# A change to a kernel

A Trainium2 kernel in Tile for eight cores. Each change is traced through the code before it is run; then its result is given, and at the end why.

## The reference

~~~python
import numpy as np
import jax
import jax.numpy as jnp
def _softmax(x, axis=-1):
    return jax.nn.softmax(x, axis=axis)
def _gelu(x):
    return jax.nn.gelu(x, approximate=True)
def _silu(x):
    return jax.nn.silu(x)
def _sigmoid(x):
    return jax.nn.sigmoid(x)
def _layernorm(x, axis=-1, eps=1e-5):
    m = jnp.mean(x, axis=axis, keepdims=True)
    v = jnp.var(x, axis=axis, keepdims=True)
    return (x - m) / jnp.sqrt(v + eps)
def _scatter_add(tgt, idx, src, axis=0):
    return tgt.at[idx].add(src)
def _segment_sum(src, seg, n):
    return jax.ops.segment_sum(src, seg, n)
kernel_name = 'mk_conv_preact_d2_conv_nchw256_49dd4a'
def setup_float32(seed: int = 0):
    np.random.seed(seed)
    _w = jnp.asarray
    def _rec_inputs():
        import jax
        import jax.numpy as jnp
        _gk = jax.random.key(0)
        x = -0.0002023 + 1 * jax.random.normal(jax.random.fold_in(_gk, 1), (8, 256, 56, 56), jnp.float32)
        return x
    x = _rec_inputs()
    def _L0_conv_setup():
        import jax, jax.numpy as jnp
        import numpy as np
        KH, KW = (3, 3)
        PAD = 1
        STRIDE = 1
        IN_CH, OUT_CH = (256, 256)
        SPARSITY = 0.9
        key = jax.random.key(0)
        kx, kw, km = jax.random.split(key, 3)
        x = jax.random.normal(kx, (8, IN_CH, 56, 56), dtype=jnp.float32)
        in_feats = IN_CH * KH * KW
        w_dense = jax.random.normal(kw, (OUT_CH, in_feats), dtype=jnp.float32) * 0.05
        mask = (jax.random.uniform(km, (OUT_CH, in_feats)) > SPARSITY).astype(jnp.float32)
        weight = w_dense * mask
        return {'x': x, 'weight': weight}
    _L0_conv_all = _L0_conv_setup()
    _L0_conv_in = {k: v for k, v in _L0_conv_all.items() if k in ('weight', )}
    del _L0_conv_all
    def _L1_conv_setup():
        import jax, jax.numpy as jnp
        from jax import lax
        import numpy as np
        WS = 4
        DIM = 8
        HEADS = 32
        TOT = 256
        CIN = 256
        COUT = 256
        NS = 1
        BN_EPS = 1e-05
        def _avg_pool5(x):
            s = lax.reduce_window(x, 0.0, lax.add, (1, 1, 5, 5), (1, 1, 1, 1), [(0, 0), (0, 0), (2, 2), (2, 2)])
            return s / 25.0
        key = jax.random.key(0)
        k0, k1, k2 = jax.random.split(key, 3)
        B, H, W = (4, 192, 192)
        x = jax.random.normal(k0, (B, CIN, H, W), jnp.float32)
        qkv_w = jax.random.normal(k1, (3 * TOT, CIN), jnp.float32) * 0.02
        proj_w = jax.random.normal(k2, (COUT, TOT * (1 + NS)), jnp.float32) * 0.02
        bn_gamma = jnp.ones((COUT,), jnp.float32)
        bn_beta = jnp.zeros((COUT,), jnp.float32)
        bn_mean = jnp.zeros((COUT,), jnp.float32)
        bn_var = jnp.ones((COUT,), jnp.float32)
        return {'x': x, 'qkv_w': qkv_w, 'proj_w': proj_w, 'bn_gamma': bn_gamma, 'bn_beta': bn_beta, 'bn_mean': bn_mean, 'bn_var': bn_var}
    _L1_conv_all = _L1_conv_setup()
    _L1_conv_in = {k: v for k, v in _L1_conv_all.items() if k in ('qkv_w', 'proj_w', 'bn_gamma', 'bn_beta', 'bn_mean', 'bn_var', )}
    del _L1_conv_all
    return {
        "x": x,
        "L0_conv_weight": _L0_conv_in["weight"],
        "L1_conv_qkv_w": _L1_conv_in["qkv_w"],
        "L1_conv_proj_w": _L1_conv_in["proj_w"],
        "L1_conv_bn_gamma": _L1_conv_in["bn_gamma"],
        "L1_conv_bn_beta": _L1_conv_in["bn_beta"],
        "L1_conv_bn_mean": _L1_conv_in["bn_mean"],
        "L1_conv_bn_var": _L1_conv_in["bn_var"],
    }
def reference_float32(x, L0_conv_weight, L1_conv_qkv_w, L1_conv_proj_w, L1_conv_bn_gamma, L1_conv_bn_beta, L1_conv_bn_mean, L1_conv_bn_var):
    import jax
    import jax.numpy as jnp
    def _L0_conv_ref(x, weight):
        import jax, jax.numpy as jnp
        import numpy as np
        KH, KW = (3, 3)
        PAD = 1
        STRIDE = 1
        IN_CH, OUT_CH = (256, 256)
        SPARSITY = 0.9
        patches = jax.lax.conv_general_dilated_patches(x, filter_shape=(KH, KW), window_strides=(STRIDE, STRIDE), padding=((PAD, PAD), (PAD, PAD)))
        B, F, Ho, Wo = patches.shape
        out = jnp.einsum('of,bfp->bop', weight, patches.reshape(B, F, Ho * Wo))
        return out.reshape(B, weight.shape[0], Ho, Wo)
    def _L1_conv_ref(x, qkv_w, proj_w, bn_gamma, bn_beta, bn_mean, bn_var):
        import jax, jax.numpy as jnp
        from jax import lax
        import numpy as np
        WS = 4
        DIM = 8
        HEADS = 32
        TOT = 256
        CIN = 256
        COUT = 256
        NS = 1
        BN_EPS = 1e-05
        def _avg_pool5(x):
            s = lax.reduce_window(x, 0.0, lax.add, (1, 1, 5, 5), (1, 1, 1, 1), [(0, 0), (0, 0), (2, 2), (2, 2)])
            return s / 25.0
        B, C, H, W = x.shape
        ws = WS
        Hn, Wn = (H // ws, W // ws)
        xw = x.reshape(B, C, Hn, ws, Wn, ws).transpose(0, 2, 4, 1, 3, 5)
        xw = xw.reshape(-1, C, ws, ws)
        N = xw.shape[0]
        qkv = jnp.einsum('nchw,oc->nohw', xw, qkv_w)
        pooled = _avg_pool5(qkv)
        msq = jnp.concatenate([qkv, pooled], axis=1)
        msq = msq.reshape(N, -1, 3 * DIM, ws * ws).transpose(0, 1, 3, 2)
        q = jax.nn.relu(msq[..., :DIM])
        k = jax.nn.relu(msq[..., DIM:2 * DIM])
        v = msq[..., 2 * DIM:]
        v = jnp.pad(v, ((0, 0), (0, 0), (0, 0), (0, 1)), constant_values=1.0)
        kv = jnp.einsum('ngld,nglm->ngdm', k, v)
        out = jnp.einsum('ngld,ngdm->nglm', q, kv)
        out = out[..., :-1] / (out[..., -1:] + 1e-15)
        out = out.transpose(0, 1, 3, 2).reshape(N, -1, ws, ws)
        Cw = out.shape[1]
        out = out.reshape(B, Hn, Wn, Cw, ws, ws).transpose(0, 3, 1, 4, 2, 5)
        out = out.reshape(B, Cw, H, W)
        y = jnp.einsum('nchw,oc->nohw', out, proj_w)
        inv = bn_gamma / jnp.sqrt(bn_var + BN_EPS)
        y = y * inv[None, :, None, None] + (bn_beta - bn_mean * inv)[None, :, None, None]
        return y
    def _gn(v, G=32, eps=1e-5):
        B_, C_, H_, W_ = v.shape
        g = v.reshape(B_, G, C_ // G, H_, W_)
        m = jnp.mean(g, axis=(2, 3, 4), keepdims=True)
        s = jnp.var(g, axis=(2, 3, 4), keepdims=True)
        return ((g - m) / jnp.sqrt(s + eps)).reshape(v.shape)
    def _ln_c(v, eps=1e-6):
        m = jnp.mean(v, axis=1, keepdims=True)
        s = jnp.var(v, axis=1, keepdims=True)
        return (v - m) / jnp.sqrt(s + eps)
    def _ln_t(v, eps=1e-5):
        m = jnp.mean(v, axis=-1, keepdims=True)
        s = jnp.var(v, axis=-1, keepdims=True)
        return (v - m) / jnp.sqrt(s + eps)
    def _to_tokens(v):
        B_, C_, H_, W_ = v.shape
        return v.reshape(B_, C_, H_ * W_).transpose(0, 2, 1)
    def _from_tokens(t, like):
        B_, C_, H_, W_ = like.shape
        return t.transpose(0, 2, 1).reshape(B_, C_, H_, W_)
    x = x + _L0_conv_ref(_gn(x), L0_conv_weight)
    x = x + _L1_conv_ref(_gn(x), L1_conv_qkv_w, L1_conv_proj_w, L1_conv_bn_gamma, L1_conv_bn_beta, L1_conv_bn_mean, L1_conv_bn_var)
    return x
_drawn_inputs = setup_float32
def setup_float32(seed=0):
    import zlib
    import numpy as np
    out = dict(_drawn_inputs(seed))
    spreads = {'L1_conv_bn_gamma': (1.0, 0.6),
     'L1_conv_bn_beta': (0.0, 0.1),
     'L1_conv_bn_mean': (0.0, 0.1),
     'L1_conv_bn_var': (1.0, 0.6)}
    factors = {}
    for name, (base, spread) in spreads.items():
        noise = np.random.default_rng([zlib.crc32(name.encode()), seed]).standard_normal(out[name].shape)
        drawn = base * np.exp(spread * noise) if base else spread * noise
        out[name] = jnp.asarray(drawn.astype(out[name].dtype))
    for name, factor in factors.items():
        out[name] = (out[name] * factor).astype(out[name].dtype)
    return out
def setup_inputs():
    return {k: jnp.asarray(v).astype(jnp.bfloat16) for k, v in setup_float32(0).items()}
def reference(**inputs):
    out = reference_float32(**{k: v.astype(jnp.float32) for k, v in inputs.items()})
    return jax.tree.map(lambda v: v.astype(jnp.bfloat16), out)
~~~

## The kernel

This version passes the check below.

~~~python
import numpy as np
import ml_dtypes
from concourse import mybir, bass
from concourse.libnrt import PhysicalAddress, logical_to_physical_core_id
import concourse.replica_groups as rg
BF = mybir.dt.bfloat16
F32 = mybir.dt.float32
A = mybir.AluOpType
AF = mybir.ActivationFunctionType
ET = mybir.EngineType
NCORE = 8
TOK = 3136
H = 56
NW = 196
def input_shard_spec():
    return {"x": (("core_a", "core_b", "hbm"), None, None, None)}
def _consts():
    p = np.arange(128)
    win, i, j = p // 16, (p // 4) % 4, p % 4
    same = win[:, None] == win[None, :]
    near = (abs(i[:, None] - i[None, :]) <= 2) & (abs(j[:, None] - j[None, :]) <= 2)
    ident = np.eye(128)
    pool = (same & near) * 0.04
    h4 = (p % 32) // 8
    hm = (h4[:, None] == (np.arange(32) // 8)[None, :]) * 1.0
    h16 = p // 8
    e = np.zeros((128, 2, 32))
    for gg in range(2):
        e[p, gg, gg * 16 + h16] = 1.0
    sel = np.zeros((128, 2, 2, 2, 128))
    for s in range(2):
        for gg in range(2):
            for hf in range(2):
                sel[32 * (2 * s + hf) + 16 * gg + h16, s, gg, hf, p] = 1.0
    ind = (win[:, None] == np.arange(8)[None, :]) * 1.0
    bf = np.concatenate([ident / 2, ident / 2, ident / 2, -ident / 2, ident, pool, hm, e.reshape(128, -1), sel.reshape(128, -1), ind, -ident], 1)
    gmat = (p[:, None] // 8 == p[None, :] // 8) / 8.0
    part = np.concatenate([gmat * (3 / 7), gmat / TOK], 1)
    eps = np.tile(np.array([1e-5, 1e-15]), (128, 1))
    f32 = np.concatenate([gmat, eps, part], 1)
    return bf.astype(ml_dtypes.bfloat16), f32.astype(np.float32)
def kernel(tc, ins, outs):
    nc = tc.nc
    V, S, G, T = nc.vector, nc.scalar, nc.gpsimd, nc.tensor
    PSUM = bass.MemoryType.PSUM
    cb_np, cf_np = _consts()
    cb_d = nc.inline_tensor(cb_np, name="cb")
    cf_d = nc.inline_tensor(cf_np, name="cf")
    zero_d = nc.inline_tensor(np.zeros((1, 4096), ml_dtypes.bfloat16), name="zeros")
    out_v = outs[0].rearrange("b (t p) h w -> p b t (h w)", p=128)
    vfix = float(0.04 / np.float32(ml_dtypes.bfloat16(0.04)))
    CH = 256
    chunks = [(2784, 128, 2816, 2912)] + [(t, CH, t, t + CH) for t in range(0, 2816, CH)] + [(2880, CH, 2912, 3136)]
    nch = len(chunks)
    groups = [(0, 8), (8, 16), (16, 24), (24, 32), (32, 39), (39, 44), (44, 51), (51, 56)]
    send_at = [max(k for k, c in enumerate(chunks) if c[2] < 224 * -(-b // 4) and c[3] > 224 * (a // 4)) for a, b in groups]
    with tc.tile_pool(name="const", bufs=1) as cp, tc.tile_pool(name="xn", bufs=2) as xp:
        rcv = [cp.tile([128, 7, 2, (b - a) * 56], BF, name=f"rcv{k}") for k, (a, b) in enumerate(groups)]
        osb = [cp.tile([128, 2, (b - a) * 56], BF, name=f"osb{k}") for k, (a, b) in enumerate(groups)]
        shared = [t[:] for t in rcv]
        S.add_instruction(mybir.InstLoadActFuncSet(act_func_set_id=6, name=nc.get_next_instruction_name(), engine=ET.Activation, ins=[], outs=[]))
        cb = cp.tile([128, cb_np.shape[1]], BF, name="cbt")
        cf = cp.tile([128, cf_np.shape[1]], F32, name="cft")
        half2, halfpm = cb[:, 0:256], cb[:, 256:512]
        ident, IP = cb[:, 512:640], cb[:, 512:768]
        Pm = cb[:, 640:768]
        hm = cb[:, 768:800]
        Em = cb[:, 800:864].rearrange("p (g m) -> p g m", g=2)
        Sel = cb[:, 864:1888].rearrange("p (s g h m) -> p s g h m", s=2, g=2, h=2)
        ind = cb[:, 1888:1896]
        nident = cb[:, 1896:2024]
        gmat, gpart, gsum = cf[:, 0:128], cf[:, 130:258], cf[:, 258:386]
        eps_gn, eps_den = cf[:, 128:129], cf[:, 129:130]
        qkvT = cp.tile([128, 2, 768], BF, name="qkvT")
        projT = cp.tile([128, 4, 256], BF, name="projT")
        bias = cp.tile([128, 2], F32, name="bias")
        nbias = cp.tile([128, 2], F32, name="nbias")
        x1w = cp.tile([128, 2, TOK], BF, name="x1w")
        vbd = [cp.tile([128, 2, 4, 512], BF, name=f"vbd{i}") for i in range(2)]
        qbd_all = cp.tile([128, 2, 4, 4, CH], BF, name="qbd")
        qbd = [qbd_all[:, i] for i in range(2)]
        flat = [t[:].rearrange("p a b c -> p (a b c)") for t in rcv]
        vin = [flat[h].rearrange("p (j r t) -> p j r t", j=4, r=56) for h in range(2)]
        eo = [flat[2 + h][:, 0:3360].rearrange("p (e r t) -> p e r t", e=2, r=56) for h in range(2)]
        with (
            tc.tile_pool(name="p1", bufs=1) as p1,
            tc.tile_pool(name="ptmp", bufs=3) as ptmp,
            tc.tile_pool(name="ps", bufs=2, space=PSUM) as ps,
            tc.tile_pool(name="pm", bufs=3, space=PSUM) as pmp,
            tc.manual_schedule(engines={ET.PE, ET.Activation, ET.DVE, ET.Pool}),
        ):
            xs = p1.tile([128, 2, TOK], BF, name="xs")
            wsb = qbd_all[:].rearrange("p i c g t -> p (i c g t)")[:, 0:4608].rearrange("p (t f) -> p t f", t=2)
            qsb = p1.tile([128, 6, 256], BF, name="qsb")
            pw = p1.tile([128, 2, 512], BF, name="pw")
            bn = p1.tile([128, 4, 2], BF, name="bn")
            convT = p1.tile([128, 2, 12, 256], BF, name="convT")
            xv = ins["x"][0].rearrange("(t p) h w -> p t (h w)", p=128)
            wv = ins["L0_conv_weight"].rearrange("(t p) f -> p t f", p=128)
            HX = 1792
            nc.sync.dma_start(out=xs[:, 0, 0:HX], in_=xv[:, 0, 0:HX])
            nc.sync.dma_start(out=xs[:, 1, 0:HX], in_=xv[:, 1, 0:HX])
            nc.sync.dma_start(out=cb[:, 0:640], in_=cb_d[:, 0:640])
            nc.sync.dma_start(out=xs[:, 0, HX:], in_=xv[:, 0, HX:])
            nc.sync.dma_start(out=xs[:, 1, HX:], in_=xv[:, 1, HX:])
            nc.sync.dma_start(out=wsb[:, 0, 0:1152], in_=wv[:, 0, 0:1152])
            nc.sync.dma_start(out=cf[:], in_=cf_d[:, :])
            nc.sync.dma_start(out=wsb[:, 0, 1152:], in_=wv[:, 0, 1152:])
            nc.sync.dma_start(out=wsb[:, 1], in_=wv[:, 1])
            for q, nm in enumerate(["gamma", "beta", "mean", "var"]):
                nc.sync.dma_start(out=bn[:, q, :], in_=ins[f"L1_conv_bn_{nm}"].rearrange("(t p) -> p t", p=128))
            nc.sync.dma_start(out=cb[:, 640:], in_=cb_d[:, 640:])
            qv = ins["L1_conv_qkv_w"].rearrange("(g h t d) c -> t g h d c", g=2, h=16, t=3)
            for t in range(3):
                for g in range(2):
                    nc.sync.dma_start(out=qsb[:, t * 2 + g, :], in_=qv[t, g])
            nc.sync.dma_start(out=pw[:], in_=ins["L1_conv_proj_w"].rearrange("(t p) f -> p t f", p=128))
            for h in range(2):
                G.memset(eo[h][:, 0, :, 0:1], 0.0)
                G.memset(eo[h][:, 1, :, 28:29], 0.0)
            def group_sums(*terms, early=False):
                pg = pmp.tile([128, 2, 512], F32, name="pge", tag="m")[:, 0] if early else ps.tile([128, 512], F32, name="pg", tag="s")
                for n, (w, me) in enumerate(terms):
                    T.matmul(pg[:, 0:2], lhsT=w, rhs=me, start=n == 0, stop=n == len(terms) - 1)
                return pg
            def rstd(pg, nm):
                gm = cp.tile([128, 2], F32, name=f"gm{nm}")
                V.tensor_copy(gm[:], pg[:, 0:2])
                nv = cp.tile([128, 1], F32, name=f"nv{nm}")
                V.scalar_tensor_tensor(nv[:], gm[:, 0:1], gm[:, 0:1], gm[:, 1:2], op0=A.mult, op1=A.subtract)
                lv = cp.tile([128, 1], F32, name=f"lv{nm}")
                S.activation(lv[:], nv[:], AF.Ln, bias=eps_gn, scale=-1.0)
                rn = cp.tile([128, 2], F32, name=f"rn{nm}")
                S.activation(rn[:, 0:1], lv[:], AF.Exp, scale=-0.5)
                return gm, rn
            def finish(gm, rn):
                V.scalar_tensor_tensor(rn[:, 1:2], gm[:, 0:1], -1.0, rn[:, 0:1], op0=A.mult, op1=A.mult)
                return rn
            def aggregate(stats, nm):
                mv = cp.tile([128, 2], F32, name=f"mv{nm}")
                V.bn_aggr(mv[:], stats)
                V.scalar_tensor_tensor(mv[:, 1:2], mv[:, 0:1], mv[:, 0:1], mv[:, 1:2], op0=A.mult, op1=A.add)
                return mv
            wtap = wsb.rearrange("p o (c y x) -> p o y x c", y=3, x=3)
            def conv_weights(kh, y, oh, eng=None):
                pt = ps.tile([128, 512], F32, name="pt", tag="s")
                g = [wtap[:, oh, y, x, kh * 128:(kh + 1) * 128] for x in range(3)]
                T.matmul(pt[:, 384:512], lhsT=g[2], rhs=ident, start=True, stop=True)
                T.matmul(pt[:, 0:128], lhsT=g[0], rhs=ident, start=True, stop=True)
                T.matmul(pt[:, 128:384], lhsT=g[0], rhs=half2, start=True, stop=False)
                T.matmul(pt[:, 128:384], lhsT=g[1], rhs=halfpm, start=False, stop=False)
                T.matmul(pt[:, 128:384], lhsT=g[2], rhs=half2, start=False, stop=True)
                dst, src = convT[:, kh, 4 * y:4 * y + 4, oh * 128:(oh + 1) * 128], pt[:].rearrange("p (j o) -> p j o", j=4)
                if eng is V:
                    V.tensor_copy(dst, src)
                else:
                    S.activation(dst, src, AF.Copy)
            def normalise(h, r0, r1, engs, parts=(0, 1)):
                src = xs[:, h, r0 * 56:r1 * 56].rearrange("p (r t e) -> p e r t", t=28, e=2)
                for e in parts:
                    dst = eo[h][:, e, r0:r1, 1 - e:29 - e]
                    if engs[e] is V:
                        V.tensor_scalar(dst, src[:, 1 - e], rn1[h][:, 0:1], rn1[h][:, 1:2], op0=A.mult, op1=A.add)
                    else:
                        S.activation(dst, src[:, 1 - e], AF.Identity, bias=rn1[h][:, 1:2], scale=rn1[h][:, 0:1])
            def transform(h, r0, r1, j, eng):
                ev, od = eo[h][:, 0, r0:r1], eo[h][:, 1, r0:r1]
                a, b, op = (
                    (ev[:, :, 1:29], ev[:, :, 0:28], A.subtract),
                    (od[:, :, 0:28], ev[:, :, 1:29], A.add),
                    (ev[:, :, 1:29], od[:, :, 0:28], A.subtract),
                    (od[:, :, 0:28], od[:, :, 1:29], A.subtract),
                )[j]
                eng.tensor_tensor(vin[h][:, j, r0:r1], a, b, op=op)
            def raw_planes(h):
                od, ev = first_rows(h)
                G.tensor_tensor(vin[h][:, 0, 0:9, 1:28], ev[:, :, 1:28], ev[:, :, 0:27], op=A.subtract)
                G.tensor_tensor(vin[h][:, 3, 0:9, 0:27], od[:, :, 0:27], od[:, :, 1:28], op=A.subtract)
                G.tensor_tensor(j1f[:, h], od, ev, op=A.add)
                G.tensor_tensor(vin[h][:, 2, 0:9], ev, od, op=A.subtract)
            def first_rows(h):
                x4 = xs[:, h, 0:504].rearrange("p (r t e) -> p e r t", t=28, e=2)
                return x4[:, 0], x4[:, 1]
            def scale_plane(h, j, gm, rn):
                od, ev = first_rows(h)
                v = vin[h][:, j, 0:9]
                if j == 1:
                    V.tensor_scalar(v, j1f[:, h], rn[:, 0:1], sh2[:, h:h + 1], op0=A.mult, op1=A.add)
                elif j == 2:
                    V.tensor_scalar(v, v, rn[:, 0:1], None, op0=A.mult)
                else:
                    c, edge, src = (slice(1, 28), slice(0, 1), ev) if j == 0 else (slice(0, 27), slice(27, 28), od)
                    V.tensor_scalar(v[:, :, c], v[:, :, c], rn[:, 0:1], None, op0=A.mult)
                    V.tensor_scalar(v[:, :, edge], src[:, :, edge], gm[:, 0:1], rn[:, 0:1], op0=A.subtract, op1=A.mult)
            def prepare(r0, r1):
                for h in range(2):
                    normalise(h, r0, r1, (S, S))
                    for j in range(4):
                        transform(h, r0, r1, j, V if j < 2 else G)
            st1 = p1.tile([128, 2, 7, 6], F32, name="st1")
            sq = p1.tile([128, 2, 2], F32, name="sq")
            scr = flat[4][:, 0:HX]
            def act_stats(n, a, b):
                S.activation(scr[:, 0:b - a], xs[:, 1, a:b], AF.Copy, accum_out=sq[:, n, 0:1])
                S.activation(scr[:, 0:b - a], xs[:, 1, a:b], AF.Square, accum_out=sq[:, n, 1:2])
            def warm(n, src=xs):
                pw_ = pmp.tile([128, 2, 512], F32, name="pwarm", tag="m")
                for _ in range(n):
                    T.matmul(pw_[:, 0, 0:448], lhsT=src[:, 0, 0:128], rhs=src[:, 0, 0:448], start=True, stop=True)
            j1f = p1.tile([128, 2, 9, 28], F32, name="j1f")
            sh2 = p1.tile([128, 2], F32, name="sh2")
            warm(12)
            raw_planes(0)
            raw_planes(1)
            act_stats(0, 0, 1344)
            act_stats(1, 2688, TOK)
            for k in range(4):
                V.bn_stats(st1[:, 0, k], xs[:, 0, k * 448:(k + 1) * 448])
            V.bn_stats(st1[:, 1, 3], xs[:, 1, 1344:HX])
            for k in range(4, 7):
                V.bn_stats(st1[:, 0, k], xs[:, 0, k * 448:(k + 1) * 448])
            me0 = aggregate(st1[:, 0], "a0")
            G.tensor_tensor(sq[:, 0], sq[:, 0], sq[:, 1], op=A.add)
            conv_weights(0, 1, 0)
            pg0 = group_sums((gmat, me0[:]), early=True)
            conv_weights(0, 0, 0)
            V.bn_stats(st1[:, 1, 4], xs[:, 1, HX:HX + 448])
            V.bn_stats(st1[:, 1, 5], xs[:, 1, HX + 448:2688])
            g0 = rstd(pg0, "a0")
            me1 = aggregate(st1[:, 1, 3:6], "a1")
            conv_weights(0, 2, 0, V)
            pg1 = group_sums((gsum, sq[:, 0]), (gpart, me1[:]), early=True)
            g1 = rstd(pg1, "a1")
            conv_weights(1, 1, 0)
            scale_plane(0, 0, *g0)
            scale_plane(0, 3, *g0)
            rn1 = [finish(*g0)]
            scale_plane(1, 0, *g1)
            scale_plane(1, 3, *g1)
            rn1.append(finish(*g1))
            conv_weights(1, 0, 0)
            conv_weights(1, 2, 0)
            bnf = p1.tile([128, 4, 2], F32, name="bnf")
            V.tensor_copy(bnf[:], bn[:])
            lb = p1.tile([128, 2], F32, name="lb")
            S.activation(lb[:], bnf[:, 3, :], AF.Ln, bias=eps_gn)
            inv = p1.tile([128, 2], F32, name="inv")
            S.activation(inv[:], lb[:], AF.Exp, scale=-0.5)
            for h in range(2):
                V.tensor_scalar(sh2[:, h:h + 1], rn1[h][:, 1:2], 2.0, None, op0=A.mult)
            for j in (1, 2):
                scale_plane(0, j, *g0)
                scale_plane(1, j, *g1)
            V.tensor_tensor(inv[:], inv[:], bnf[:, 0, :], op=A.mult)
            mi = p1.tile([128, 2], F32, name="mi")
            V.tensor_tensor(mi[:], bnf[:, 2, :], inv[:], op=A.mult)
            V.tensor_tensor(bias[:], bnf[:, 1, :], mi[:], op=A.subtract)
            pws = p1.tile([128, 2, 4, 4, 32], BF, name="pws")
            def later_weights(k):
                if k == 1:
                    for t in range(2):
                        V.tensor_scalar(
                            pws[:, t].rearrange("p c g m -> p g c m"),
                            pw[:, t].rearrange("p (g c m) -> p g c m", g=4, c=4),
                            inv[:, t:t + 1], None, op0=A.mult,
                        )
                if k == 7:
                    pt = ps.tile([128, 4, 2, 128], BF, name="ptp", tag="s")
                    for c in range(4):
                        for oh in range(2):
                            T.transpose(pt[:, c, oh], pws[:, oh, c].rearrange("p g m -> p (g m)"), ident)
                    S.activation(projT[:].rearrange("p c o -> p (c o)"), pt[:].rearrange("p c t o -> p (c t o)"), AF.Copy)
                if k in (8, 9):
                    kh = k - 8
                    pt = ps.tile([128, 6, 128], BF, name="ptq", tag="s")
                    for q in range(6):
                        T.transpose(pt[:, q], qsb[:, q, kh * 128:(kh + 1) * 128], ident)
                    S.activation(qkvT[:, kh], pt[:].rearrange("p q o -> p (q o)"), AF.Copy)
            def second_stats(t):
                mv = cp.tile([128, 2], F32, name=f"mvb{t}")
                V.bn_aggr(mv[:], st2[:, t])
                me = cp.tile([128, 2], F32, name=f"meb{t}")
                V.tensor_tensor(me[:, 0:1], mv[:, 0:1], bias[:, t:t + 1], op=A.subtract)
                V.scalar_tensor_tensor(me[:, 1:2], me[:, 0:1], me[:, 0:1], mv[:, 1:2], op0=A.mult, op1=A.add)
                return me
            def finish_biased(gm, rn, t):
                V.tensor_tensor(nbias[:, t:t + 1], bias[:, t:t + 1], gm[:, 0:1], op=A.add)
                V.scalar_tensor_tensor(rn[:, 1:2], nbias[:, t:t + 1], -1.0, rn[:, 0:1], op0=A.mult, op1=A.mult)
                return rn
            st2 = p1.tile([128, 2, 7, 6], F32, name="st2")
            held = []
            def outputs(k, oh, sx, m):
                dst = x1w[:, oh, k * 448:(k + 1) * 448].rearrange("p (s w i j e) -> p s e i w j", s=2, w=14, i=4, e=2)
                for e in range(2):
                    for q in range(2):
                        V.tensor_tensor(
                            dst[:, q, e],
                            sx[:, e, q * 112:(q + 1) * 112].rearrange("p (i w j) -> p i w j", i=4, j=2),
                            m[3 * e][:, q * 112:(q + 1) * 112].rearrange("p (i w j) -> p i w j", i=4, j=2),
                            op=A.subtract,
                        )
                V.bn_stats(st2[:, oh, k], x1w[:, oh, k * 448:(k + 1) * 448])
            for k in range(7):
                if 0 < k < 6:
                    prepare(8 * k + 9, min(8 * k + 17, 56))
                if k == 1:
                    for z in [v[:].rearrange("p b c f -> p (b c f)") for v in vbd] + [q.rearrange("p c g t -> p (c g t)") for q in qbd]:
                        nc.sync.dma_start(out=z, in_=zero_d[0:1, :].broadcast_to([128, 4096]))
                for oh in range(2):
                    pm = pmp.tile([128, 2, 512], F32, name="pm", tag="m")
                    final = k == 6
                    m = [pm[:, j // 2, (j % 2) * 224:(j % 2) * 224 + 224] for j in range(4)]
                    seq = [(kh, y) for kh in range(2) for y in (1, 0, 2)]
                    order = [(j, kh, y) for j in (0, 3, 1, 2) for kh, y in seq]
                    for j, kh, y in order:
                        r0 = 1 if (k == 0 and y == 0) else 0
                        r1 = 7 if (k == 6 and y == 2) else 8
                        first, last = (kh, y) == (0, 1), (kh, y) == (1, 2)
                        T.matmul(
                            m[j].rearrange("p (r t) -> p r t", t=28)[:, r0:r1],
                            lhsT=convT[:, kh, y * 4 + j, oh * 128:(oh + 1) * 128],
                            rhs=vin[kh][:, j, 8 * k + r0 + y - 1:8 * k + r1 + y - 1],
                            start=first, stop=last and (j in (1, 2) or not final),
                        )
                        if last and k == 0 and oh == 0 and j != 2:
                            for kh in range(2):
                                conv_weights(kh, (0, 3, 1).index(j), 1)
                        if last and j in (0, 3) and final:
                            e = 0 if j == 0 else 1
                            T.matmul(
                                m[j].rearrange("p (r t) -> p r t", t=28),
                                lhsT=nident,
                                rhs=xs[:, oh, k * 448:(k + 1) * 448].rearrange("p (r t e) -> p e r t", t=28, e=2)[:, e],
                                start=False, stop=True,
                            )
                    c1 = ptmp.tile([128, 224], F32, name="c1")
                    S.activation(c1[:], m[1], AF.Identity, bias=bias[:, oh:oh + 1])
                    if (k, oh) == (6, 0):
                        outputs(*held.pop(0))
                    sd = ptmp.tile([128, 2, 224], F32, name="sd")
                    V.tensor_tensor(sd[:, 0], c1[:], m[2], op=A.add)
                    V.tensor_tensor(sd[:, 1], c1[:], m[2], op=A.subtract)
                    if not final:
                        sx = ptmp.tile([128, 2, 224], F32, name="sx")
                        G.tensor_tensor(
                            sx[:].rearrange("p e (r t) -> p e r t", t=28), sd[:].rearrange("p e (r t) -> p e r t", t=28),
                            xs[:, oh, k * 448:(k + 1) * 448].rearrange("p (r t e) -> p e r t", t=28, e=2), op=A.add,
                        )
                    else:
                        sx = sd
                    held.append((k, oh, sx, m))
                    if len(held) > 1 or final:
                        outputs(*held.pop(0))
                    if (k, oh) == (6, 0):
                        mes = [second_stats(0)]
                    if k == 0 and oh == 0:
                        prepare(9, 17)
                later_weights(k)
            later_weights(8)
            later_weights(9)
            pgs = [group_sums((gmat, mes[0][:]))]
            later_weights(7)
            warm(5, x1w)
            mes.append(second_stats(1))
            g0 = rstd(pgs[0], "b0")
            pgs.append(group_sums((gmat, mes[1][:])))
            warm(4, x1w)
            g1 = rstd(pgs[1], "b1")
            rn2 = [finish_biased(*g0, 0), finish_biased(*g1, 1)]
            warm(3, x1w)
        with (
            tc.tile_pool(name="p2", bufs=2) as p2,
            tc.tile_pool(name="pbig", bufs=3, space=PSUM) as pb,
            tc.tile_pool(name="psml", bufs=2, space=PSUM) as ps,
            tc.collective(replica_groups=[list(range(NCORE))], shared_outs=shared, sems=len(groups)) as cc,
            tc.manual_schedule(engines={ET.PE, ET.Activation, ET.DVE, ET.Pool, ET.SP}),
        ):
            def big(nm):
                return pb.tile([128, 1024], F32, name=nm, tag="b")
            def small(nm):
                return ps.tile([128, 512], F32, name=nm, tag="s")
            st = [dict() for _ in chunks]
            def warm(n):
                pw_ = big("pwarm")
                for _ in range(n):
                    T.matmul(pw_[:, 0:448], lhsT=x1w[:, 0, 0:128], rhs=x1w[:, 0, 0:448], start=True, stop=True)
            def blocks(i):
                return [(b, min(128, chunks[i][1] - 128 * b)) for b in range((chunks[i][1] + 127) // 128)]
            def norm(i):
                t0, n = chunks[i][:2]
                xn = st[i]["xn"] = xp.tile([128, 2, CH], BF, name="xn")
                for t in range(2):
                    V.tensor_scalar(xn[:, t, 0:n], x1w[:, t, t0:t0 + n], rn2[t][:, 0:1], rn2[t][:, 1:2], op0=A.mult, op1=A.add)
            def qkv(i, b):
                if b >= len(blocks(i)):
                    return
                m = blocks(i)[b][1]
                xn = st[i]["xn"]
                if b == 0:
                    st[i]["raw"] = p2.tile([128, 2, 1024], BF, name="raw")
                pq = big("pqkv")
                for kh in range(2):
                    w = xn[:, kh, b * 128:b * 128 + m]
                    T.matmul(pq[0:m, 0:512], lhsT=w, rhs=qkvT[:, kh, 0:512], start=kh == 0, stop=kh == 1)
                    T.matmul(pq[0:m, 512:768], lhsT=w, rhs=qkvT[:, kh, 512:768], start=kh == 0, stop=kh == 1)
                S.activation(st[i]["raw"][0:m, b, 0:768], pq[0:m, 0:768], AF.Copy)
            def relu_k(i):
                m0, nb = blocks(i)[0][1], len(blocks(i))
                kr = st[i]["kr"] = p2.tile([128, 2, 512], BF, name="kr", bufs=3)
                V.tensor_scalar(kr[0:m0, 0:nb, 0:256], st[i]["raw"][0:m0, 0:nb, 256:512], 0.0, None, op0=A.max)
            def pool_kv(i, b):
                if b >= len(blocks(i)):
                    return
                m = blocks(i)[b][1]
                if b == 0:
                    st[i]["pp"] = big("pp")[:].rearrange("p (b f) -> p b f", b=2)
                T.matmul(st[i]["pp"][0:m, b, :], lhsT=Pm[0:m, 0:m], rhs=st[i]["raw"][0:m, b, 256:768], start=True, stop=True)
            def pooled(i):
                raw, kr, pp = st[i]["raw"], st[i]["kr"], st[i]["pp"]
                nb, m = len(blocks(i)), blocks(i)[0][1]
                S.activation(raw[0:m, 0:nb, 768:1024], pp[0:m, 0:nb, 256:512], AF.Copy, scale=vfix)
                S.activation(kr[0:m, 0:nb, 256:512], pp[0:m, 0:nb, 0:256], AF.Relu)
                for p in range(0, m, 16):
                    eng = nc.gpsimd if i == 0 and p in (16, 80) else nc.sync
                    eng.dma_start(out=vbd[i % 2][p:p + 16, 0:nb, (p // 16) % 4, :], in_=raw[p:p + 16, 0:nb, 512:1024])
            def q_transposed(i, b):
                if b >= len(blocks(i)):
                    return
                m = blocks(i)[b][1]
                if b == 0:
                    st[i]["qT"] = p2.tile([128, 2, 2, CH], BF, name="qT", bufs=3)
                pq = small("pq")[:].rearrange("p (g s t) -> p g s t", g=2, s=2)
                ipv = IP.rearrange("p (s t) -> p s t", s=2)[0:m, :, 0:m]
                for gg in range(2):
                    T.matmul(pq[:, gg, :, 0:m], lhsT=st[i]["raw"][0:m, b, gg * 128:(gg + 1) * 128], rhs=ipv, start=True, stop=True)
                S.activation(st[i]["qT"][:, :, :, b * 128:b * 128 + m].rearrange("p s g t -> p g s t"), pq[:, :, :, 0:m], AF.Relu)
            def z_sums(i):
                n = chunks[i][1]
                bl = blocks(i)
                nw, nb = bl[0][1] // 16, len(bl)
                pz = small("pz")[:, 0:64].rearrange("p (b g w) -> p b g w", b=2, g=4)
                st[i]["zs"] = zs = p2.tile([128, 4, 2, 8], F32, name="zs")
                for b, m in bl:
                    for g in range(4):
                        T.matmul(pz[:, b, g, 0:nw], lhsT=st[i]["kr"][0:m, b, g * 128:(g + 1) * 128], rhs=ind[0:m, 0:nw], start=True, stop=True)
                S.activation(zs[:, :, 0:nb, 0:nw], pz[:, 0:nb, :, 0:nw].rearrange("p b g w -> p g b w"), AF.Copy)
            def q_z(i, b):
                if b >= len(blocks(i)):
                    return
                zs, m = st[i]["zs"], blocks(i)[b][1]
                if b == 0:
                    st[i]["qz"] = p2.tile([128, 4, CH], BF, name="qz")
                w = slice(b * 128, b * 128 + m)
                G.tensor_tensor(
                    st[i]["qz"][:, :, w].rearrange("p g (w t) -> p g w t", t=16),
                    st[i]["qT"][:, :, :, w].rearrange("p s g (w t) -> p (s g) w t", t=16),
                    zs[:, :, b, 0:m // 16].unsqueeze(3).broadcast_to([128, 4, m // 16, 16]),
                    op=A.mult,
                )
            def denominators(i):
                hn = chunks[i][1] // 2
                pd = small("pd")
                for s in range(2):
                    for hf in range(2):
                        j = 2 * s + hf
                        for gg in range(2):
                            T.matmul(pd[32 * j:32 * j + 32, 0:hn], lhsT=Em[:, gg], rhs=st[i]["qz"][:, 2 * s + gg, hf * hn:(hf + 1) * hn], start=gg == 0, stop=gg == 1, tile_position=(0, 32 * j))
                ld = p2.tile([128, CH // 2], F32, name="ld")
                S.activation(ld[:, 0:hn], pd[:, 0:hn], AF.Ln, bias=eps_den)
                rd = st[i]["rd"] = p2.tile([128, CH // 2], BF, name="rd")
                S.activation(rd[:, 0:hn], ld[:, 0:hn], AF.Exp, scale=-1.0)
            def q_over_den(i):
                n = chunks[i][1]
                hn = n // 2
                pr = big("prd")[:].rearrange("p (s g t) -> p s g t", s=2, g=2)
                for s in range(2):
                    for gg in range(2):
                        for hf in range(2):
                            T.matmul(pr[:, s, gg, hf * hn:(hf + 1) * hn], lhsT=Sel[:, s, gg, hf], rhs=st[i]["rd"][:, 0:hn], start=True, stop=True)
                qn = st[i]["qn"] = p2.tile([128, 4, CH], BF, name="qn")
                V.tensor_tensor(qn[:, :, 0:n], st[i]["qT"][:, :, :, 0:n].rearrange("p s g t -> p (s g) t"), pr[:, :, :, 0:n].rearrange("p s g t -> p (s g) t"), op=A.mult)
            def spread_q(i):
                n, qn = chunks[i][1], st[i]["qn"]
                for c in range(4):
                    eng = nc.sync if i == nch - 2 else nc.scalar if i == nch - 1 and c % 2 else nc.gpsimd
                    eng.dma_start(out=qbd[i % 2][32 * c:32 * c + 32, :, c, 0:n], in_=qn[32 * c:32 * c + 32, :, 0:n])
            def k_t_v(i, which=(0, 1)):
                if 0 in which:
                    st[i]["kv"] = p2.tile([128, 2, 32, 32], BF, name="kv", bufs=2)
                kv = st[i]["kv"]
                for b, m in blocks(i):
                    if b not in which:
                        continue
                    nr = m // 64
                    pkv = big("pkv")[:].rearrange("p (r c) -> p r c", r=2)
                    for g in range(4):
                        for r in range(nr):
                            for c in range(4):
                                o = g * 128 + c * 32
                                T.matmul(
                                    pkv[32 * c:32 * c + 32, r, g * 128:(g + 1) * 128].rearrange("p (w m) -> p w m", w=4),
                                    lhsT=st[i]["kr"][64 * r:64 * r + 64, b, o:o + 32],
                                    rhs=vbd[i % 2][64 * r:64 * r + 64, b, :, o:o + 32],
                                    start=True, stop=True, tile_position=(64 * r, 32 * c),
                                )
                    V.tensor_tensor(
                        kv[:, b, 0:16 * nr],
                        pkv[:, 0:nr].rearrange("p r (a m) -> p (r a) m", m=32),
                        hm.unsqueeze(1).broadcast_to([128, 16 * nr, 32]),
                        op=A.mult,
                    )
            def q_kv(i):
                n = chunks[i][1]
                pn = big("pn")
                for w in range(n // 16):
                    b, r, w4 = w // 8, (w // 4) % 2, w % 4
                    for g in range(4):
                        T.matmul(
                            pn[32 * g:32 * g + 32, w * 64:(w + 1) * 64].rearrange("p (c t) -> p c t", c=4),
                            lhsT=st[i]["kv"][:, b, r * 16 + g * 4 + w4, :],
                            rhs=qbd[i % 2][:, g, :, w * 16:(w + 1) * 16],
                            start=True, stop=True, tile_position=(0, 32 * g),
                        )
                att = st[i]["att"] = p2.tile([128, 4, CH], BF, name="att")
                S.activation(
                    att[:, :, 0:n].rearrange("p c (w t) -> p c w t", t=16),
                    pn[:, 0:4 * n].rearrange("p (w c t) -> p c w t", c=4, t=16),
                    AF.Copy,
                )
            def project(i):
                c0, n, ta, tb = chunks[i]
                py = small("py")[:].rearrange("p (o t) -> p o t", o=2)
                for oh in range(2):
                    for c in range(4):
                        T.matmul(py[:, oh, 0:n], lhsT=projT[:, c, oh * 128:(oh + 1) * 128], rhs=st[i]["att"][:, c, 0:n], start=c == 0, stop=c == 3)
                for oh in range(2):
                    for sp in range(ta // 224, -(-tb // 224)):
                        t, te = max(ta, 224 * sp), min(tb, 224 * sp + 224)
                        w = slice((t - 224 * sp) // 16, (te - 224 * sp) // 16)
                        for gi, (a, b) in enumerate(groups):
                            i0, i1 = max(a, 4 * sp), min(b, 4 * sp + 4)
                            if i0 >= i1:
                                continue
                            rows = slice(i0 - 4 * sp, i1 - 4 * sp)
                            V.tensor_tensor(
                                osb[gi][:, oh, (i0 - a) * 56:(i1 - a) * 56].rearrange("p (i w j) -> p w i j", w=14, j=4)[:, w],
                                py[:, oh, t - c0:te - c0].rearrange("p (w i j) -> p w i j", i=4, j=4)[:, :, rows],
                                x1w[:, oh, t:te].rearrange("p (w i j) -> p w i j", i=4, j=4)[:, :, rows],
                                op=A.add,
                            )
            def exchange(snd, rec, eng=nc.gpsimd):
                for arm in tc.SwitchCoreId([ET.Pool] if eng is nc.gpsimd else [ET.Pool, ET.SP], n=128):
                    me = arm.logical % 8
                    base = arm.logical - me
                    pa0 = PhysicalAddress.from_phys(logical_to_physical_core_id(base))
                    if me != 0:
                        if snd is not None:
                            mask = rg.get_dma_mask_from_physical(arm.pa.phys, pa0.phys)
                            cc.remote_dma(rcv[snd][:, me - 1], osb[snd][:], remote_sem=cc.sems[snd], pid=pa0.pnc, routing_id=pa0.rid, dma_engine_mask=mask)
                        continue
                    if snd is not None:
                        a, b = groups[snd]
                        nc.gpsimd.dma_start(out=out_v[:, 0, :, a * 56:b * 56], in_=osb[snd][:])
                    if rec is not None:
                        k, r0, r1 = rec
                        if k == 0 and r0 == 0:
                            cc.wait_entry_barrier(synchronizes=[])
                        if r0 == 0:
                            inc = sum(
                                bin(rg.get_dma_mask_from_physical(logical_to_physical_core_id(base + r), pa0.phys)).count("1")
                                for r in range(1, 8)
                            )
                            cc.wait_inc(cc.sems[k], inc, acquire=[rcv[k][:]])
                        a, b = groups[k]
                        eng.dma_start(
                            out=out_v[:, 1 + r0:1 + r1, :, a * 56:b * 56].rearrange("p r t n -> p (r t) n"),
                            in_=rcv[k][:, r0:r1].rearrange("p r t n -> p (r t) n"),
                        )
            todo = []
            def send_after(j):
                if j in send_at:
                    k = send_at.index(j)
                    exchange(k, None)
                    todo.extend([(k, 0, 4), (k, 4, 7)])
            def write_some():
                for rec in todo[:2]:
                    exchange(None, rec)
                del todo[:2]
            norm(0)
            for i in range(nch + 3):
                now, prev, prev2, prev3 = (j if 0 <= j < nch else None for j in (i, i - 1, i - 2, i - 3))
                if now is not None:
                    qkv(now, 0)
                    if prev3 is not None:
                        q_kv(prev3)
                    qkv(now, 1)
                if i == 0:
                    warm(4)
                if i + 1 < nch:
                    norm(i + 1)
                if now is not None:
                    relu_k(now)
                if now is None and prev is not None:
                    g = send_at.index(prev3)
                    q_kv(prev3)
                    warm(6)
                    denominators(prev)
                    project(prev3)
                    exchange(g, None)
                    q_kv(prev2)
                    q_over_den(prev)
                    spread_q(prev)
                    write_some()
                    project(prev2)
                    exchange(g + 1, None)
                    exchange(None, (g, 0, 7), nc.sync)
                    k_t_v(prev)
                    warm(5)
                    q_kv(prev)
                    exchange(None, (g + 1, 0, 7), nc.sync)
                    warm(3)
                    project(prev)
                    exchange(g + 2, None)
                    exchange(None, (g + 2, 0, 7), nc.sync)
                    break
                if prev is not None:
                    denominators(prev)
                if i in (1, 2):
                    warm(3)
                pool_kv(now, 0)
                if prev3 is not None:
                    project(prev3)
                    send_after(prev3)
                pool_kv(now, 1)
                pooled(now)
                if prev is not None:
                    q_over_den(prev)
                    if now == nch - 1:
                        spread_q(prev)
                    k_t_v(prev, (0,))
                q_transposed(now, 0)
                if prev is not None:
                    k_t_v(prev, (1,))
                q_transposed(now, 1)
                z_sums(now)
                for b in range(2):
                    q_z(now, b)
                if prev is not None and now != nch - 1:
                    spread_q(prev)
                write_some()
~~~

## The check

Each version is built for the chip and then run in the instruction-level simulator with its race detector on. The run must end, and the outputs must be finite and agree with the reference within bounds. A version can fail by a data race, a semaphore race, a deadlock, NaN or inf, wrong values, a read of memory that it has not written, or a refusal by the build. The simulator fills memory that was never written with NaN and refuses most reads of bytes that still belong to an earlier tile. Tile gives a tile its slot at its first write; tiles of one tag take their slots in the order in which the code first writes them, while other ready work may be reordered; a deadlock over slots is found when the kernel is built. The race detector takes semaphore waits and drains, with what follows from them, as order. Queue order serves between TensorE's matmuls and transposes, except in the row-tile case below; on another engine it does not order a compute instruction's write after an earlier compute instruction's read, whatever the distance. It also counts as data races, when nothing orders them, two engines on one PSUM bank and 32-partition quadrant, reads included; two matmuls from different row tiles of one tiling mode into one bank and quadrant; and two Pool instructions in which different Q7 cores both read or both write the same 16 partitions, the cores being counted from each operand's start partition. A wait on an engine's compute instruction covers its earlier compute instructions. Most reads of SBUF or PSUM bytes last written under another tensor's name are refused, padding included.

## Change 1, to the kernel above

~~~diff
--- before.py
+++ after.py
@@ -598,8 +598,6 @@
                     warm(4)
                 if i + 1 < nch:
                     norm(i + 1)
-                if now is not None:
-                    relu_k(now)
                 if now is None and prev is not None:
                     g = send_at.index(prev3)
                     q_kv(prev3)
@@ -623,6 +621,9 @@
                     exchange(g + 2, None)
                     exchange(None, (g + 2, 0, 7), nc.sync)
                     break
+                if prev2 is not None:
+                    k_t_v(prev2, (0,))
+                relu_k(now)
                 if prev is not None:
                     denominators(prev)
                 if i in (1, 2):
@@ -637,10 +638,11 @@
                     q_over_den(prev)
                     if now == nch - 1:
                         spread_q(prev)
-                    k_t_v(prev, (0,))
                 q_transposed(now, 0)
-                if prev is not None:
-                    k_t_v(prev, (1,))
+                if prev2 is not None:
+                    k_t_v(prev2, (1,))
+                if now == nch - 1:
+                    k_t_v(prev)
                 q_transposed(now, 1)
                 z_sums(now)
                 for b in range(2):
~~~

### Trace

1. Hunks in order.
   - Hunk 1 removes `relu_k(now)` after `norm(i + 1)`. It touches `kr` (bufs=3) and `raw`.
   - Hunk 2 adds, after the tail's `break`, `k_t_v(prev2, (0,))` and then `relu_k(now)`. It touches `pkv` (tag "b", 3 slots), `kv` (bufs=2), `kr` and `vbd`.
   - Hunk 3 removes `k_t_v(prev, (0,))`, turns `k_t_v(prev, (1,))` into `k_t_v(prev2, (1,))`, and adds a whole `k_t_v(prev)` when `now == nch - 1`.

2. Trip counts. `chunks` has 1 + 11 + 1 = 13 entries, so nch = 13. Chunk 0 has 128 tokens (one block) and the others have 256 (two blocks). The tail runs at i = 13 with prev = 12, prev2 = 11, prev3 = 10, and then breaks. Chunks 0 to 10 get k_t_v as prev2 at i = 2 to 12, chunk 11 gets it at i = 12 as prev, and chunk 12 in the tail. Every chunk is served once per block.

3. Does `relu_k(now)` ever run with now None? After the break point i ≤ 12, so now is a number. Its input `raw[...,256:512]` is copied by `qkv(now, ·)` earlier in the trip. The readers of `kr`, `z_sums(now)` and k_t_v, come later. This closes.

4. `kr` slots: relu_k(i) needs the slot of chunk i−3. The last reader of that chunk is k_t_v((i−1)−2) in trip i−1, both halves. At i = 5, chunks 3, 4 and 5 are live and chunk 2 finished at i = 4. Three slots are enough.

5. `kv` slots: at i = 5, kv(3) takes the slot of kv(1), which `q_kv(prev3)` read at i = 4. At i = 12, kv(10) takes the slot of kv(8), read at i = 11, and kv(11) takes the slot of kv(9), read by q_kv(9) at the head of i = 12. In the tail, kv(12) takes the slot of kv(10), read by `q_kv(prev3)` there. Uses follow production: q_kv(1) is at i = 4 and k_t_v(1) at i = 3. No slot cycle.

6. PSUM tag "b" in a middle trip is pqkv, pn, pqkv, pkv, pp, prd, pkv. `pkv` is emptied by the VectorE multiply into `kv`, which stands before `relu_k(now)` on that queue and needs only kr and vbd of chunk i−2. pp is emptied by `pooled(now)` before the second pkv. No wait points to later work on the same queue.

7. `vbd` is a pair of fixed tiles indexed `vbd[i % 2]`. `pooled(now)` writes `vbd[i % 2][p:p + 16, 0:nb, (p // 16) % 4, :]`, for every p from 0 to 112 and both blocks. k_t_v reads `vbd[i % 2][64 * r:64 * r + 64, b, :, o:o + 32]` with its own chunk number. In the base, k_t_v(prev) read the opposite parity from the one that `pooled(now)` wrote. Now prev2 = i − 2 has the same parity as now. Is the old content read before it is replaced?

8. Block 0, i = 3: `k_t_v(prev2, (0,))` reads vbd[1], block 0, before `pooled(3)` in program order, so it gets chunk 1's v. Tile makes the overwriting DMA wait for that read. Block 0 is right.

9. Block 1, i = 3: the order is `pool_kv(now, 1)`, `pooled(now)`, `q_over_den(prev)`, `q_transposed(now, 0)`, `k_t_v(prev2, (1,))`. `pooled(3)` has nb = 2, so it already put chunk 3's v into vbd[1], block 1. k_t_v(1, (1,)) then multiplies `st[1]["kr"]`, block 1, with chunk 3's v. Tile tracks this as an ordinary read after write and adds the wait, so it is ordered and the bytes are finite and written under the name vbd.

10. Extent: i = 2 is harmless, since chunk 0 has no block 1. For i = 3 to 12, chunks 1 to 10 take block 1 from chunks 3 to 12. Chunks 11 and 12 are right: at i = 12 `pooled(12)` writes vbd[0] while k_t_v(11) reads vbd[1], and the tail has no pooled. About 1,280 of 3,136 tokens get kv from the wrong windows.

11. Can that wait hang? The DMAs of `pooled(now)` need ScalarE results whose inputs, `raw` and `pp`, were issued on TensorE before. The remote waits on SP come only in the tail. TensorE stalls, but it is released.

12. Size: the denominators use the right k sums, but the numerators mix unrelated k and v. The attention term in those columns becomes essentially uncorrelated with the right one. A rough estimate puts its error at a few percent of the output spread, more where the batch-norm scale is large, well above bf16 rounding. The exact bound is not printed.

13. Weighing: slots, order and reads of fresh memory hold. The fault of step 9 is met on every schedule and gives finite, wrong outputs. The forecast is wrong values, with the unprinted bound as the remaining doubt.

Verdict before the run: it gives wrong values (chance of passing: 5 in 100).

### Result

The version gave wrong values.

~~~text
AssertionError: relative error 4.112099e-02 > 2e-2
assert 0.0411209937904228 < 0.02
~~~

## Trying a fix

Step 9 found this fault: `k_t_v(prev2, (1,))` follows `pooled(now)`, so block 1 of chunks 1 to 10 takes the wrong v. The measured 4.112099e-02 against 2e-2 is that error. The half must read `vbd` before `pooled(now)`; moving it needs no third tile.

~~~diff
--- before.py
+++ after.py
@@ -634,4 +634,6 @@
                     send_after(prev3)
                 pool_kv(now, 1)
+                if prev2 is not None:
+                    k_t_v(prev2, (1,))
                 pooled(now)
                 if prev is not None:
@@ -640,6 +642,4 @@
                         spread_q(prev)
                 q_transposed(now, 0)
-                if prev2 is not None:
-                    k_t_v(prev2, (1,))
                 if now == nch - 1:
                     k_t_v(prev)
~~~

Both halves now read `vbd` before `pooled(now)` rewrites that parity, and its DMAs wait for them. Tag "b" becomes pqkv, pn, pqkv, pkv, pp, pkv, prd: the second pkv takes the slot of the second pqkv, already copied out, while pp stays open in another. The `kr` and `kv` lifetimes still fit three and two slots, and no space is added. An ordering fault is the small remaining risk. Chance of passing: 93 in 100.

The patched version passed the check.

The pass confirms that the early read of block 1 gives right values, and that neither a slot deadlock nor a race was reported; the patched version was not run on a chip. The patch cures the fault and keeps the delay of one trip. It gives up the place of that half between the two `q_transposed` calls, and `pooled(now)`'s DMAs into `vbd` wait for both halves' reads in the same trip.

## Why change 1 failed

Tile orders conflicting accesses as the code writes them, so it keeps a wrong order of calls faithfully. A hand-indexed pair such as `vbd[i % 2]` holds two chunks, and a reader two chunks behind has to stand wholly before the write in its trip. Before the change `k_t_v(prev)` read the other parity, so its place around `pooled(now)` did not matter. A chip would execute the same order and compute the same wrong products, so it would be harmed too (not run).

The trace in hindsight. The forecast was right, and step 9 decided it. Step 10's counts hold: ten second blocks of 128 tokens each give 1,280 of the 3,136 tokens. Step 11's sentence on the remote waits on SP holds: `wait_inc` by default executes nothing and holds no engine, but a later read of an acquired buffer waits for the count, and the only such reads issued from SP are the tail's `nc.sync` DMAs out of `rcv`. Its slip is to name `raw` as issued on TensorE: ScalarE writes `raw`, from the PSUM tile `pq` of `qkv`. Its conclusion of no hang stands, and the patched version ran to the end as well. Step 12 rested on a rough estimate, "a few percent of the output spread"; the result, about 4.1 percent, settles that doubt and the unprinted bound, 2 percent.

To carry over. When a consumer is moved one pipeline trip later, recount every buffer it reads that is indexed by a hand-written modulus, and compare each half of the consumer with the place of the next write to the same index.
